# A change to a kernel

A Trainium2 kernel in raw Bass. Each change is traced through the code before it is run; then its result is given, and at the end why.

## The inputs

From the reference program:

~~~python
kernel_name = 'mk_decoder_preln_d2_seqx_r8_2d64e8'
~~~

The reference program's inputs, by name, type and shape:

~~~text
x: float32 [32, 64, 128]
ctx_512: float32 [32, 64, 64]
itok_BxS2xS_0_7: int32 [32, 64, 64]
L0_attn_wq: float32 [128, 128]
L0_attn_bq: float32 [128]
L0_attn_wk: float32 [128, 128]
L0_attn_bk: float32 [128]
L0_attn_wv: float32 [128, 128]
L0_attn_bv: float32 [128]
L0_attn_wo: float32 [128, 128]
L0_attn_bo: float32 [128]
L0_xattn_Wq: float32 [128, 1024]
L0_xattn_Wk: float32 [64, 1024]
L0_xattn_Wv: float32 [64, 1024]
L0_xattn_Wo: float32 [1024, 128]
L0_xattn_bo: float32 [128]
L0_ffn_W1: float32 [128, 32]
L0_ffn_b1: float32 [32]
L0_ffn_W2: float32 [32, 8]
L0_ffn_b2: float32 [8]
L0_ffn_Wa: float32 [8, 128, 512]
L0_ffn_Wb: float32 [8, 512, 128]
L1_attn_Wq: float32 [128, 128]
L1_attn_Wk: float32 [128, 128]
L1_attn_Wv: float32 [128, 128]
L1_attn_Wo: float32 [128, 128]
L1_attn_norm_w: float32 [16]
L1_xattn_proj_in: float32 [8, 256, 128]
L1_xattn_proj_out: float32 [8, 128, 256]
L1_ffn_Wr: float32 [128, 16]
L1_ffn_br: float32 [16]
L1_ffn_W1: float32 [16, 128, 512]
L1_ffn_W3: float32 [16, 128, 512]
L1_ffn_W2: float32 [16, 512, 128]
L1_ffn_gamma: float32 [16, 128]
L1_ffn_beta: float32 [16, 128]
~~~

## The kernel

This version passes the check below. Parts that the changes do not touch are left out, as marked.

~~~python
from contextlib import ExitStack
import numpy as np
import concourse.bass as bass
from concourse import mybir
from concourse.alu_op_type import AluOpType as ALU
ACT = mybir.ActivationFunctionType
AX = mybir.AxisListType
F32 = mybir.dt.float32
I32 = mybir.dt.int32
U32 = mybir.dt.uint32
F32R = mybir.dt.float32r
B, S, D = 32, 64, 128
P = 128
T = B * S // P
EPS = 1e-5
H0, DH0 = 16, 8
HX, DX = 16, 64
CD = 64
JX = HX * CD // P
E0, F0, K0, R0 = 8, 512, 3, 32
H1, D1 = 8, 16
EX, FX = 8, 256
E1, F1, K1 = 16, 512, 2
SLOTS = (K1 * B * S + E1 * (P - 1)) // P + 1
CAP = T * P
SPARE_ROW = E1 * CAP
IDLE = K1 * B * S
CONST_WIDTHS = [P, P + H0, H1, P, P, E1, SLOTS, E1, K1 * T, 1]
G = 4
class Signal:
    def __init__(self, sem, base, per=1, unit=1, credit=0):
        self.sem, self.base, self.per, self.unit, self.credit = sem, base, per, unit, credit
        self.item, self.k = None, 0
    def did(self, instruction, n):
        self.item, self.k = n, self.k + 1 if n == self.item else 1
        assert self.k <= self.per
        instruction.then_inc(self.sem, self.unit)
        return self.at(n, self.k)
    def did_after(self, engine, n, *marks):
        after(engine, *marks)
        engine.sem_inc(self.sem, self.unit)
    def at(self, n, k=None):
        if n < -self.credit:
            return None
        return self, n, (self.per if k is None else k)
class Line(Signal):
    def __init__(self, sem, unit=1):
        super().__init__(sem, 0, 1, unit)
        self.count = 0
    def did(self, instruction):
        self.count += 1
        return super().did(instruction, Item(self.count - 1))
    def all(self):
        return self.at(Item(self.count - 1))
class Alternating:
    def __init__(self, even, odd):
        self.pair = even, odd
    def did(self, instruction, n):
        return self.pair[n.c % 2].did(instruction, n.half())
    def at(self, n):
        return self.pair[n.c % 2].at(n.half())
class Signals:
    def __init__(self, nc, ctx):
        self.nc, self.ctx, self.made, self.used = nc, ctx, {}, {}
    def new(self, count, per=1, unit=1, credit=0, queue="own"):
        kept = self.made.setdefault((unit, queue), [])
        k = self.used.setdefault((unit, queue), 0)
        if k == len(kept):
            kept.append([self.ctx.enter_context(self.nc.semaphore(f"{queue}_{unit}_{k}")), 0])
        self.used[(unit, queue)] = k + 1
        if credit:
            self.nc.vector.sem_inc(kept[k][0], credit * per * unit)
        base = kept[k][1] + credit * per * unit
        kept[k][1] = base + count * per * unit
        return Signal(kept[k][0], base, per, unit, credit)
    def alternating(self, count, per=1, queue="own"):
        return Alternating(self.new(-(-count // 2), per, 16, queue=queue), self.new(count // 2, per, 16, queue=queue))
    def recycle(self):
        self.used = {}
class Item:
    def __init__(self, c, i=None, scale=0):
        self.c, self.i, self.scale = c, i, scale
    def __sub__(self, d):
        return Item(self.c - d, self.i, self.scale)
    def __add__(self, d):
        return self - -d
    def upto(self, last):
        return self if self.i is not None else Item(min(self.c, last))
    def half(self):
        return Item(self.c // 2, self.i, self.scale // 2)
    def __lt__(self, other):
        return self.c < other
    def __eq__(self, other):
        return other is not None and self.c == other.c and self.i is other.i
    def times(self, a, b=0):
        return self.c * a + b if self.i is None else self.i * (self.scale * a) + (self.c * a + b)
def after(engine, *marks):
    latest = {}
    for signal, n, k in filter(None, marks):
        reached = n.c * signal.per + k
        if signal not in latest or reached > latest[signal][0]:
            latest[signal] = reached, n
    for signal, (reached, n) in latest.items():
        u = signal.unit
        engine.wait_ge(signal.sem, n.times(signal.per * u, (reached - n.c * signal.per) * u + signal.base))
def exact_product(nc, out, lhsT, rhs):
    (lhsT, lhsT_low), (rhs, rhs_low) = ([x.bitcast(F32R) for x in pair] for pair in (lhsT, rhs))
    nc.tensor.matmul(out, lhsT, rhs, start=True, stop=False)
    nc.tensor.matmul(out, lhsT_low, rhs, start=False, stop=False)
    return nc.tensor.matmul(out, lhsT, rhs_low, start=False, stop=True)
def pipeline(nc, count, steps):
    depth = max(lag for lag, _ in steps)
    def at(m, parity, low=0, high=None):
        for lag, step in steps:
            if high is None or low <= m.c - lag < high:
                step(m - lag, (parity - lag) % 2)
    start = depth + 2
    passes = max(0, count - start) // 2
    for m in range(start):
        at(Item(m), m % 2, 0, count)
    if passes:
        with nc.Fori(0, passes) as i:
            for u in range(2):
                at(Item(start + u, i, 2), (start + u) % 2)
    for m in range(start + 2 * passes, count + depth):
        at(Item(m), m % 2, 0, count)
def build(nc, a, out, stages=6):
    a = dict(a)
    a["routes_w"] = nc.dram_tensor("routes_w", (B, E0), F32, kind="Internal").ap()
    a["routed_rows"] = nc.dram_tensor("routed_rows", (SPARE_ROW + P, D + 1), F32, kind="Internal").ap()
    a["answers"] = nc.dram_tensor("answers", (IDLE + SLOTS * P, D), F32, kind="Internal").ap()
    ctx = ExitStack()
    with ctx:
        def sem(name):
            return ctx.enter_context(nc.semaphore(name))
        def sb(name, shape, dt=F32, at=None):
            return (at or ctx).enter_context(nc.sbuf_tensor(name, shape, dt))
        def twice(name, shape, dt=F32, at=None):
            return [sb(f"{name}{u}", shape, dt, at) for u in range(2)]
        PE, DVE, ACTE, POOL, SP = nc.tensor, nc.vector, nc.scalar, nc.gpsimd, nc.sync
# ... lines 141 to 143 left out
        bank = [ctx.enter_context(nc.psum_tensor(f"bank{k}", [P, 512], F32)) for k in range(8)]
        pe_line, dve_line, act_line, pool_line, sp_line = (Line(sem(f"{n}_line")) for n in ("pe", "dve", "act", "pool", "sp"))
        spare = sem("spare")
        def apart(engine, *marks):
            after(engine, *marks)
            engine.sem_inc(spare)
        def stage_end(keep=False):
            ends = [line.did(engine.drain()) for engine, line in
                    ((PE, pe_line), (DVE, dve_line), (ACTE, act_line), (POOL, pool_line))]
            for engine in (PE, DVE, ACTE, POOL, SP):
                after(engine, *ends)
            if not keep:
                signals.recycle()
        def chain(*instructions):
            for make in instructions:
                done = dve_line.did(make())
                after(DVE, done)
            return done
        def fill(dst, value):
            after(POOL, pool_line.all() if pool_line.count else None)
            return pool_line.did(nc.gpsimd.memset(dst, value))
        def loads(name):
            return Line(sem(name), 16)
        def load(line, dst, src, queue=SP):
            return line.did(queue.dma_start(dst, src))
        def row(src, parts=P):
            return src.rearrange("(o n) -> o n", o=1).to_broadcast([parts, src.shape[0]])
        X = sb("X", [P, T, D])
        HT = sb("HT", [P, T, P])
        consts = sb("consts", [P, a["consts"].shape[1]])
        at = iter(np.cumsum([0] + CONST_WIDTHS).tolist())
        ident, same_head0, head_of1, causal, before, ids, slot_start, first_rows, places_of, idle_place = (
            consts[:, c:c + w] for c, w in zip(at, CONST_WIDTHS))
        neghalf = sb("neghalf", [P, H1])
        hT = twice("hT", [P, P])
        o_tok, oT = twice("o_tok", [P, D]), twice("oT", [P, P])
        norm_sets = [tuple(twice(f"{name}_{k}_", [P, w]) for name, w in (("h", D), ("stat", 6), ("mv", 2), ("ve", 1), ("rstd", 1)))
                     for k in range(2)]
        pad_row = sb("pad_row", [P, D + 1])
        pooled = sb("pooled", [P, B])
        narrow_mem = sb("narrow_mem", [P, 2 * E0 * F0])
        wza = narrow_mem[:, 0:E0 * F0].rearrange("p (e f) -> p e f", e=E0)
        wzb = narrow_mem[:, E0 * F0:].rearrange("p (e c d) -> p e c d", e=E0, d=D)
        assert 2 * E0 * F0 == E1 * F1
        w2e = narrow_mem[:].rearrange("p (e d) -> p e d", d=D)
        ZONE_PART = E0 * F0 // T
        wpi, wpo = sb("wpi", [P, EX, FX]), sb("wpo", [P, EX, FX // P, D])
        rw1, rw2, rb1, rb2 = sb("rw1", [P, R0]), sb("rw2", [R0, E0]), sb("rb1", [R0, 1]), sb("rb2", [B, E0])
        wqk1, wv1, wo1, nw1 = sb("wqk1", [P, 2, D]), sb("wv1", [P, D]), sb("wo1", [P, D]), sb("nw1", [P, 1])
        wr, br = sb("wr", [P, E1]), sb("br", [P, E1])
        r_ld, a_ld, t_ld = loads("router_loaded"), loads("causal_weights_loaded"), loads("router1_loaded")
        first_ld, zones_ld, ens_ld = loads("first_loaded"), loads("zone_weights_loaded"), loads("ensemble_weights_loaded")
        experts_ld, narrow_ld = loads("expert_weights_loaded"), loads("expert_second_weights_loaded")
        chosen = sb("chosen", [P, T, S], I32)
        weight = sb("weight", [P, T, CD])
        picked, gate = sb("picked", [P, G, S]), sb("gate", [P, T, EX])
        ghid = twice("ghid", [P, F0 // P, G * P])
        g_ld = loads("gates_loaded")
        wz = ExitStack()
        wza_high, wza_low, HT_low0 = sb("wza_high", [P, E0 * F0], at=wz), sb("wza_low", [P, E0 * F0], at=wz), sb("HT_low0", [P, T, P], at=wz)
        out_st, padded = loads("stored"), loads("rows_padded")
        x_view = a["x"].rearrange("b s d -> (b s) d").rearrange("(t p) d -> p t d", p=P)
        load(first_ld, X[:], x_view)
        load(first_ld, consts[:], a["consts"])
        neghalf_set = fill(neghalf[:], -0.5)
        def splitter(src, high, low):
            rounded, lowered = new(T), new(T)
            def step(n, u):
                m = rounded.did(v.tensor_copy(high(n).bitcast(F32R), src(n)), n)
                after(POOL, m)
                lowered.did(nc.gpsimd.tensor_tensor(low(n).bitcast(F32R), src(n), high(n), ALU.subtract), n)
            return step
        class Norm:
            def __init__(self, turn_bank, keep=None, pool_step=None, count=T, buffers=0, sharing=None, credit=0,
                         h_of=None, hT_of=None, low=None, sums=None):
                self.turn, self.pool_step, self.sharing = turn_bank, pool_step, sharing or (lambda n: None)
                self.low, self.sums = low, sums
                if low is not None:
                    self.lowered = new(count, 2 if sums is not None else 1)
                self.hT_of = hT_of or (lambda n, u: hT[u][:] if keep is None else keep[:, n.times(1), :])
                self.h_of = h_of or (lambda n, u: norm_sets[buffers][0][u][:])
                _, self.stat, self.mv, self.ve, self.rstd = norm_sets[buffers]
                self.stats, self.root, self.normed = new(count, 3, credit=credit), new(count, credit=credit), new(count, credit=credit)
                self.turned, self.moved = new(count, credit=credit), new(count, credit=credit)
                self.added = new(count, credit=credit) if pool_step else None
            def moments(self, n, u, *ready):
                apart(DVE, *ready, self.normed.at(n - 2), self.stats.at(n - 2))
                self.stats.did(v.bn_stats(self.stat[u][:], X[:, n.times(1), :]), n)
            def gather(self, n, u):
                apart(DVE, self.stats.at(n, 1), self.normed.at(n - 2))
                self.stats.did(v.bn_aggr(self.mv[u][:], self.stat[u][:]), n)
            def invert(self, n, u):
                after(DVE, self.stats.at(n, 2), self.root.at(n - 2))
                done = self.stats.did(v.tensor_scalar(self.ve[u][:], self.mv[u][:, 1:2], EPS, None, ALU.add), n)
                after(POOL, done, self.normed.at(n - 2))
                self.root.did(nc.gpsimd.tensor_tensor(self.rstd[u][:], self.ve[u][:], neghalf[:, 0:1], ALU.pow), n)
            def begin(self, n, u, *ready):
                self.moments(n, u, *ready)
                self.gather(n, u)
                self.invert(n, u)
            def finish(self, n, u, *read, free=None):
                after(DVE, free, self.root.at(n), self.stats.at(n), self.turned.at(n - 2), self.added.at(n - 2) if self.added else None)
                x, h = X[:, n.times(1), :], self.h_of(n, u)
                normed = self.normed.did(v.tensor_scalar(h, x, self.mv[u][:, 0:1], self.rstd[u][:, 0:1],
                                                         ALU.subtract, ALU.mult), n)
                if self.added:
                    after(POOL, normed)
                    self.added.did(self.pool_step(n, u, x, h), n)
                after(PE, normed, self.moved.at(n - 1), self.sharing(n), self.lowered.at(n - 1) if self.low is not None else None)
                turned = self.turned.did(nc.tensor.transpose(self.turn, h, ident), n)
                after(ACTE, turned, *read)
                dst = self.hT_of(n, u)
                self.moved.did(nc.scalar.activation(dst.bitcast(F32R) if self.low is not None else dst, self.turn, ACT.Copy), n)
            def lower(self, n, u):
                after(DVE, self.moved.at(n))
                self.lowered.did(v.tensor_tensor(self.low[:, n.times(1), :].bitcast(F32R), self.turn, self.hT_of(n, u), ALU.subtract), n)
                if self.sums is not None:
                    self.lowered.did(v.tensor_reduce(self.sums[:, bass.ds(n.times(2), 2)],
                                                     self.turn.rearrange("p (b n) -> p b n", b=2), AX.X, ALU.add), n)
        w1 = ExitStack()
        wq0, wkv0, wo0 = sb("wq0", [P, D], at=w1), sb("wkv0", [P, 2 * D], at=w1), sb("wo0", [P, D], at=w1)
        bq0, bkv0, bo0 = sb("bq0", [P, 1], at=w1), sb("bkv0", [P, 2 * D], at=w1), sb("bo0", [P, D], at=w1)
        load(first_ld, wq0[:], a["L0_attn_wq"])
        load(first_ld, wkv0[:, 0:D], a["L0_attn_wk"])
        load(first_ld, wkv0[:, D:2 * D], a["L0_attn_wv"])
        load(first_ld, wo0[:], a["L0_attn_wo"], ACTE)
        load(first_ld, bq0[:], a["L0_attn_bq"].rearrange("(n o) -> n o", o=1), ACTE)
        load(first_ld, bkv0[:, 0:D], row(a["L0_attn_bk"]), ACTE)
        load(first_ld, bkv0[:, D:2 * D], row(a["L0_attn_bv"]), ACTE)
        load(first_ld, bo0[:], row(a["L0_attn_bo"]), ACTE)
        wqk = sb("wqk", [P, JX, P], at=w1)
        wvo = sb("wvo", [P, JX, D], at=w1)
        box = sb("box", [P, D], at=w1)
        q_exps, q_pos, qf, k_exps, k_pos, kf = (twice(n, [P, P], at=w1) for n in ("q_exps", "q_pos", "qf", "k_exps", "k_pos", "kf"))
        kvb = twice("kvb", [P, 2 * D + H0], at=w1)
        kvsum = twice("kvsum", [P, 2, D + H0], at=w1)
        den = twice("den", [P, H0], at=w1)
        w1a = ExitStack()
        wqT = sb("wqT", [P, JX, P], at=w1a)
        wkT = sb("wkT", [P, JX, P], at=w1a)
        wvT = sb("wvT", [P, JX, P], at=w1a)
        wox = sb("wox", [P, JX, D], at=w1a)
        cx_ld = loads("cross_weights_loaded")
        fill(wkT[:], 0.0)
        zeroed = fill(wvT[:], 0.0)
        load(cx_ld, wqT[:], a["L0_xattn_WqT"].rearrange("(j p) n -> p j n", p=P))
        load(cx_ld, wox[:], a["L0_xattn_Wo"].rearrange("(j p) n -> p j n", p=P))
        load(cx_ld, box[:], row(a["L0_xattn_bo"]))
        after(SP, zeroed)
        for w, name in ((wkT, "L0_xattn_WkT"), (wvT, "L0_xattn_WvT")):
            src = a[name].rearrange("(j g p) n -> g p j n", g=2, p=DX)
            for g in range(2):
                load(cx_ld, w[g * DX:(g + 1) * DX, :, g * CD:(g + 1) * CD], src[g])
        load(r_ld, rw1[:], a["L0_ffn_W1"])
        load(r_ld, rw2[:], a["L0_ffn_W2"])
        load(r_ld, rb1[:], a["L0_ffn_b1"].rearrange("(n o) -> n o", o=1))
        load(r_ld, rb2[:], row(a["L0_ffn_b2"], B))
        load(a_ld, wqk1[:, 0, :], a["L1_attn_WqT"])
        load(a_ld, wqk1[:, 1, :], a["L1_attn_WkT"])
        load(a_ld, wv1[:], a["L1_attn_WvT"])
        load(a_ld, wo1[:], a["L1_attn_WoT"])
        for k in range(H1):
            load(a_ld, nw1[k * D1:(k + 1) * D1, :], a["L1_attn_norm_w"].rearrange("(n o) -> n o", o=1))
        load(t_ld, wr[:], a["L1_ffn_Wr"])
        load(t_ld, br[:], row(a["L1_ffn_br"]))
        load(zones_ld, wza, a["L0_ffn_Wa"].rearrange("e d f -> d e f"))
        load(zones_ld, wzb.rearrange("p e c d -> p (e c) d"), a["L0_ffn_Wb"].rearrange("e (c p) d -> p (e c) d", p=P))
        load(ens_ld, wpi[:], a["proj_inT"])
        load(ens_ld, wpo[:].rearrange("p e c i -> p (e c) i"), a["proj_outT"].rearrange("e (c p) i -> p (e c) i", p=P))
        for u in range(2):
            fill(kvb[u][:, 2 * D:], 1.0)
        for engine in (PE, DVE, ACTE, POOL):
            after(engine, pool_line.all(), first_ld.all())
        norm = Norm(bank[0][:, 0:P], pool_step=lambda n, u, x, h: nc.gpsimd.tensor_tensor(x, x, bo0[:], ALU.add))
        made, q_read, biased, k_read, q_mapped, k_mapped = new(T, 2), new(T, 2), new(T), new(T, 2), new(T), new(T)
        sums_made, sums_masked, applied, divided = new(T, 2), new(T, 2), new(T), new(T, 3)
        o_turned, o_moved, projected, streamed = new(T), new(T), new(T), new(T)
        sum_banks = bank[3], bank[7]
        def attn_project(n, u):
            after(PE, norm.moved.at(n), q_read.at(n - 1), biased.at(n - 1))
            made.did(nc.tensor.matmul(bank[1][:, 0:P], wq0[:], hT[u][:], start=True, stop=True), n)
            made.did(nc.tensor.matmul(bank[2][:, 0:2 * D], hT[u][:], wkv0[:], start=True, stop=True), n)
        def attn_exps(n, u):
            after(ACTE, made.at(n, 1), q_mapped.at(n - 2))
            q_read.did(nc.scalar.activation(q_exps[u][:], bank[1][:, 0:P], ACT.Exp, bias=bq0[:, 0:1]), n)
            q_read.did(nc.scalar.activation(q_pos[u][:], bank[1][:, 0:P], ACT.Relu, bias=bq0[:, 0:1]), n)
            after(DVE, made.at(n), k_read.at(n - 2), sums_made.at(n - 2))
            m = biased.did(v.tensor_tensor(kvb[u][:, 0:2 * D], bank[2][:, 0:2 * D], bkv0[:], ALU.add), n)
            after(ACTE, m, k_mapped.at(n - 2))
            k_read.did(nc.scalar.activation(k_exps[u][:], kvb[u][:, 0:D], ACT.Exp), n)
            k_read.did(nc.scalar.activation(k_pos[u][:], kvb[u][:, 0:D], ACT.Relu), n)
        def attn_map(n, u):
            for mapped, read, exps, pos, dst, before_ in ((q_mapped, q_read.at(n), q_exps, q_pos, qf, applied.at(n - 2)),
                                                          (k_mapped, k_read.at(n), k_exps, k_pos, kf, sums_made.at(n - 2))):
                after(DVE, read, before_)
                mapped.did(v.scalar_tensor_tensor(out=dst[u][:], in0=exps[u][:], scalar=1.0, in1=pos[u][:],
                                                  op0=ALU.min, op1=ALU.add), n)
        def attn_sums(n, u):
            after(PE, k_mapped.at(n), biased.at(n), sums_masked.at(n - 1))
            for b in range(2):
                rows = slice(b * S, b * S + S)
                sums_made.did(nc.tensor.matmul(sum_banks[b][:, 0:D + H0], kf[u][rows, :], kvb[u][rows, D:], start=True, stop=True), n)
        def attn_mask(n, u):
            after(DVE, sums_made.at(n), applied.at(n - 2))
            for b in range(2):
                sums_masked.did(v.tensor_tensor(kvsum[u][:, b, :], sum_banks[b][:, 0:D + H0], same_head0, ALU.mult), n)
        def attn_apply(n, u):
            after(PE, sums_masked.at(n), q_mapped.at(n), divided.at(n - 1))
            for b in range(2):
                m = nc.tensor.matmul(bank[4][b * S:b * S + S, 0:D + H0], qf[u][:, b * S:b * S + S], kvsum[u][:, b, :],
                                     start=True, stop=True)
            applied.did(m, n)
        def attn_guard(n, u):
            after(DVE, applied.at(n), divided.at(n - 2), o_turned.at(n - 2))
            divided.did(v.tensor_scalar(den[u][:], bank[4][:, D:D + H0], 1e-6, None, ALU.add), n)
        def attn_invert(n, u):
            after(DVE, divided.at(n, 1))
            divided.did(v.reciprocal(den[u][:], den[u][:]), n)
        def attn_divide(n, u):
            after(DVE, divided.at(n, 2))
            divided.did(v.tensor_tensor(
                o_tok[u][:].rearrange("p (h e) -> p h e", h=H0), bank[4][:, 0:D].rearrange("p (h e) -> p h e", h=H0),
                den[u][:].unsqueeze(2).to_broadcast([P, H0, DH0]), ALU.mult), n)
        def attn_turn(n, u):
            after(PE, divided.at(n), o_moved.at(n - 1))
            m = o_turned.did(nc.tensor.transpose(bank[5][:, 0:P], o_tok[u][:], ident), n)
            after(ACTE, m, projected.at(n - 2))
            o_moved.did(nc.scalar.activation(oT[u][:], bank[5][:, 0:P], ACT.Copy), n)
        def attn_out(n, u):
            after(PE, o_moved.at(n), streamed.at(n - 1))
            projected.did(nc.tensor.matmul(bank[6][:, 0:P], oT[u][:], wo0[:], start=True, stop=True), n)
        def attn_stream(n, u):
            after(DVE, projected.at(n), norm.added.at(n))
            x = X[:, n.times(1), :]
            streamed.did(v.tensor_tensor(x, x, bank[6][:, 0:P], ALU.add), n)
        nc.scalar.preload_act_table(ACT.Exp)
        pipeline(nc, T, [(4, attn_sums), (5, attn_apply), (1, lambda n, u: norm.finish(n, u, made.at(n - 2))), (2, attn_project), (7, attn_out), (6, attn_turn), (0, norm.moments), (4, attn_mask), (0, norm.gather),(5, attn_guard),  (0, norm.invert),(5, attn_invert),  (3, attn_map), (5, attn_divide),  (2, attn_exps), (7, attn_stream)])
        stage_end()
        after(PE, cx_ld.all())
        for j in range(JX):
            quarter = slice((j % 4) * P, (j % 4 + 1) * P)
            nc.tensor.matmul(bank[j // 4][:, quarter], wqT[:, j, :], wkT[:, j, :], start=True, stop=True)
            m = nc.tensor.matmul(bank[2 + j // 4][:, quarter], wvT[:, j, :], wox[:, j, :], start=True, stop=True)
        m = pe_line.did(m)
        after(DVE, m)
        after(ACTE, m)
        for k in range(2):
            fours = slice(4 * k, 4 * k + 4)
            dve_line.did(v.tensor_copy(wqk[:, fours, :], bank[k][:].rearrange("p (j n) -> p j n", j=4)))
            act_line.did(nc.scalar.activation(wvo[:, fours, :], bank[2 + k][:].rearrange("p (j n) -> p j n", j=4), ACT.Copy))
        stage_end()
        w1a.close()
        if stages >= 2:
            w2 = ExitStack()
            qx = twice("qx", [P, JX, P], at=w2)
            pr = twice("pr", [P, HX, S], at=w2)
            prT = twice("prT", [P, JX, P], at=w2)
            ov = twice("ov", [P, JX, P], at=w2)
            ctxT = twice("ctxT", [P, 2, P], at=w2)
            ctxd = twice("ctxd", [P, 2, P], at=w2)
            top, tot = twice("top", [P, HX], at=w2), twice("tot", [P, HX], at=w2)
            for u in range(2):
                fill(ctxT[u][:], 0.0)
                fill(ctxd[u][:], 0.0)
            after(SP, pool_line.all())
            keys_in, vals_in = signals.alternating(T, 2, "keys"), signals.alternating(T, 2, "keys")
            norm = Norm(bank[6][:, 0:P], pool_step=lambda n, u, x, h: nc.gpsimd.tensor_tensor(x, x, box[:], ALU.add),
                        sharing=lambda n: zone_norm.lowered.at(n - ZONE_LAG))
            zone_norm = Norm(bank[6][:, P:2 * P], keep=HT, buffers=1, sharing=lambda n: norm.moved.at((n + (ZONE_LAG - 1)).upto(T - 1)),
                             pool_step=lambda n, u, x, h: nc.gpsimd.tensor_tensor(x, x, h, ALU.add), low=HT_low0, sums=pooled)
            ZONE_LAG = 5
            queried, q_moved = new(T, 2), new(T, 2)
            scored, shifted, raised = new(T, 2), new(T, 4), new(T, 2)
            summed, shared = new(T, 4), new(T, 2)
            p_turned, p_moved, mixed, mix_moved = new(T, 2), new(T, 2), new(T, 2), new(T, 2)
            projected, streamed = new(T), new(T)
            def keys_load(n, u):
                after(SP, scored.at(n - 2))
                for g in range(2):
                    d = slice(g * S, (g + 1) * S)
                    keys_in.did(SP.dma_start(ctxT[u][d, :, d], a["ctxT"][bass.ds(n.times(2), 2)].rearrange("b c m -> c b m")), n)
            def values_load(n, u):
                after(SP, mixed.at(n - 2))
                for g in range(2):
                    d = slice(g * S, (g + 1) * S)
                    vals_in.did(SP.dma_start(ctxd[u][d, :, d], a["ctx_512"][bass.ds(n.times(2), 2)].rearrange("b m c -> m b c")), n)
            def cross_query(n, u):
                after(PE, norm.moved.at(n), q_moved.at(n - 1))
                for k in range(2):
                    for j in range(4):
                        m = nc.tensor.matmul(bank[k][:, j * P:(j + 1) * P], wqk[:, 4 * k + j, :], hT[u][:], start=True, stop=True)
                    m = queried.did(m, n)
                    after(ACTE, m, scored.at(n - 2))
                    q_moved.did(nc.scalar.activation(qx[u][:, 4 * k:4 * k + 4, :], bank[k][:].rearrange("p (j n) -> p j n", j=4), ACT.Copy), n)
            def cross_score(n, u):
                after(PE, q_moved.at(n), keys_in.at(n), shifted.at(n - 1))
                for k in range(2):
                    for j in range(4):
                        for b in range(2):
                            m = nc.tensor.matmul(bank[2 + k][b * S:(b + 1) * S, j * P:(j + 1) * P],
                                                 qx[u][:, 4 * k + j, b * S:(b + 1) * S], ctxT[u][:, b, :], start=True, stop=True)
                    heads = slice(8 * k, 8 * k + 8)
                    s = bank[2 + k][:].rearrange("p (h m) -> p h m", h=8)
                    after(DVE, scored.did(m, n), p_turned.at(n - 2))
# ... lines 448 to 452 left out
            def cross_share(n, u):
                for k in range(2):
                    heads = slice(8 * k, 8 * k + 8)
                    after(DVE, raised.at(n, k + 1), shared.at(n - 2))
                    after(DVE, summed.did(v.tensor_reduce(tot[u][:, heads], pr[u][:, heads, :], AX.X, ALU.add), n))
                    m = summed.did(v.reciprocal(tot[u][:, heads], tot[u][:, heads]), n)
                    after(POOL, m)
                    shared.did(nc.gpsimd.tensor_tensor(pr[u][:, heads, :], pr[u][:, heads, :],
                                                       tot[u][:, heads].unsqueeze(2).to_broadcast([P, 8, S]), ALU.mult), n)
            def cross_turn(n, u):
                for k in range(2):
                    after(PE, shared.at(n, k + 1), mix_moved.at(n - 1))
                    for j in range(4 * k, 4 * k + 4):
                        m = nc.tensor.transpose(bank[4 + k][:, (j % 4) * P:(j % 4 + 1) * P],
                                                pr[u][:, 2 * j:2 * j + 2, :].rearrange("p h m -> p (h m)"), ident)
                    after(ACTE, p_turned.did(m, n), mixed.at(n - 2))
                    p_moved.did(nc.scalar.activation(prT[u][:, 4 * k:4 * k + 4, :],
                                                     bank[4 + k][:].rearrange("p (j n) -> p j n", j=4), ACT.Copy), n)
            def cross_mix(n, u):
                after(PE, p_moved.at(n), vals_in.at(n))
                for b in range(2):
                    m = mixed.did(nc.tensor.matmul(bank[4 + b][:], ctxd[u][:, b, :], prT[u][:, :, b * S:(b + 1) * S],
                                                   start=True, stop=True), n)
                    after(ACTE, m, projected.at(n - 2))
                    mix_moved.did(nc.scalar.activation(ov[u][:, :, b * S:(b + 1) * S],
                                                       bank[4 + b][:].rearrange("p (j n) -> p j n", j=JX), ACT.Copy), n)
            def cross_out(n, u):
                after(PE, mix_moved.at(n), streamed.at(n - 1))
                for j in range(JX):
                    m = nc.tensor.matmul(bank[7][:, 0:D], ov[u][:, j, :], wvo[:, j, :], start=(j == 0), stop=(j == JX - 1))
                after(DVE, projected.did(m, n), norm.added.at(n))
                x = X[:, n.times(1), :]
                streamed.did(v.tensor_tensor(x, x, bank[7][:, 0:D], ALU.add), n)
            for engine in (DVE, POOL):
                after(engine, zones_ld.all())
            zone_part = lambda w: lambda n: w[:, bass.ds(n.times(ZONE_PART), ZONE_PART)]
            split_weights = splitter(*map(zone_part, (narrow_mem[:, 0:E0 * F0], wza_high, wza_low)))
            pipeline(nc, T, [(0, keys_load), (2, values_load), (3, cross_turn),
                             (1, lambda n, u: norm.finish(n, u, queried.at(n - 2))), (ZONE_LAG, zone_norm.finish),
                             (0, norm.moments), (4, lambda n, u: zone_norm.moments(n, u, streamed.at(n))),
                             (0, norm.gather), (4, zone_norm.gather), (0, norm.invert), (4, zone_norm.invert),
                             (2, cross_score), (2, cross_share), (3, cross_mix), (1, cross_query), (ZONE_LAG, zone_norm.lower),
                             (0, split_weights), (3, cross_out)])
# ... lines 496 to 498 left out
        def experts(count, chunks, w_up, w_up_low, tokens_low, w_down, hid, gate, gelu, beside=None, behind=None, gated=None):
# ... lines 500 to 502 left out
            widened = new(total, chunks)
            by_act = new(total, chunks if gelu else chunks // 2, credit=back)
            by_dve = None if gelu else new(total, chunks // 2, credit=back)
            narrowed, streamed = new(total), new(total, G, credit=2)
            after(DVE, gated)
            def widen(g, e, n):
                tokens, low = (t[:, bass.ds(g * G, G), :] for t in (HT, tokens_low))
                for c in range(chunks):
                    up = ups[(e * chunks + c) % len(ups)]
                    act_reads = bool(gelu) or c % 2 == 0
                    after(PE, (by_act if act_reads else by_dve).at(n - back, c + 1 if gelu else None))
                    m = widened.did(exact_product(nc, up[:], [w[:, e, c * P:(c + 1) * P] for w in (w_up, w_up_low)], (tokens, low)), n)
                    dst = hid[e % 2][:, c, :]
                    if act_reads:
                        after(ACTE, m)
                        by_act.did(nc.scalar.activation(dst, up[:], gelu or ACT.Relu), n)
                    else:
                        after(DVE, m)
                        by_dve.did(v.tensor_scalar(dst, up[:], 0.0, None, ALU.max), n)
            def narrow(g, e, n):
                after(PE, by_act.at(n), None if gelu else by_dve.at(n), streamed.at(n - 2))
                o = outs[e % 2]
                for j in range(G):
# ... lines 526 to 533 left out
            def group(g, item):
                for e in range(count + 1):
                    if e < count:
                        widen(g, e, item(e))
                    if e > 0:
                        narrow(g, e - 1, item(e - 1))
                    if e < count:
                        yield e
            if behind is None:
                with nc.Fori(0, T // G) as g:
                    for e in group(g, lambda e: Item(e, g, count)):
                        if beside:
                            beside(g, e, Item(e, g, count))
                return
            for e in group(0, Item):
                pass
            with nc.Fori(0, T // G - 1) as i:
                for e in group(i + 1, lambda e: Item(e + count, i, count)):
                    behind(e, Item(0, i, 1), streamed.at(Item(count - 1, i, count)))
            for e in range(count):
                behind(e, Item(T // G - 1), streamed.at(Item(total - 1)))
        load(g_ld, chosen[:], a["itok_tokens"].rearrange("(t p) k -> p t k", p=P))
        load(g_ld, weight[:], a["ctx_tokens"].rearrange("(t p) k -> p t k", p=P))
        if stages >= 3:
            w3 = ExitStack()
            sent, routes_ld = loads("routes_sent"), loads("routes_loaded")
            rh, prob, one = sb("rh", [R0, B], at=w3), sb("prob", [B, E0], at=w3), sb("one", [B, 1], at=w3)
            best, best_atf = sb("best", [B, 8], at=w3), sb("best_atf", [B, 8], at=w3)
# ... lines 562 to 566 left out
            pad_made = chain(lambda: v.tensor_copy(pad_row[:, D:], idle_place))
            after(PE, r_ld.all())
            m = pe_line.did(nc.tensor.matmul(bank[6][0:R0, 0:B], rw1[:], pooled[:], start=True, stop=True))
            after(ACTE, m, r_ld.all())
            m = act_line.did(nc.scalar.activation(rh[:], bank[6][0:R0, 0:B], ACT.Tanh, bias=rb1[:, 0:1], scale=1.0 / S))
            after(PE, m)
            m = pe_line.did(nc.tensor.matmul(bank[7][0:B, 0:E0], rh[:], rw2[:], start=True, stop=True))
            after(DVE, m, r_ld.all())
            m = chain(lambda: v.tensor_tensor(prob[:], bank[7][0:B, 0:E0], rb2[:], ALU.add),
                      lambda: v.tensor_reduce(one[:], prob[:], AX.X, ALU.max),
# ... lines 577 to 589 left out
            for k in range(K0):
                dst = zone_b if k == 0 else picked0
                m = chain(lambda: v.tensor_scalar(dst[:], ids[0:B, 0:E0], best_atf[:, k:k + 1], best[:, k:k + 1],
                                                  ALU.is_equal, ALU.mult))
# ... lines 594 to 596 left out
            load(sent, a["routes_w"], zone_b[:])
            after(SP, sent.all())
            for g in range(2):
                load(routes_ld, zone_w[g * S:(g + 1) * S, :, :],
# ... lines 601 to 604 left out
        if stages >= 3:
            after(DVE, g_ld.all())
            after(PE, zones_ld.all())
            assert E0 == EX
            gates = new(T // G * E0, 2, credit=1)
            def make_gate(g, e, n):
                tiles = bass.ds(g * G, G)
                after(DVE, gates.at(n - 1))
                after(DVE, gates.did(v.scalar_tensor_tensor(out=picked[:], in0=chosen[:, tiles, :], scalar=float(e),
                                                            in1=weight[:, tiles, :], op0=ALU.is_equal, op1=ALU.mult), n))
                gates.did(v.tensor_reduce(gate[:, tiles, e:e + 1], picked[:], AX.X, ALU.add), n)
            wza_high, wza_low = (w[:].rearrange("p (e f) -> p e f", e=E0) for w in (wza_high, wza_low))
            experts(E0, F0 // P, wza_high, wza_low, HT_low0, wzb, ghid, zone_w, ACT.Gelu_apprx_tanh, make_gate, gated=routes_ld.all())
            stage_end()
            w3.close()
            wz.close()
        w13 = sb("w13", [P, E1, 2 * F1])
        wpi_high, wpi_low = sb("wpi_high", [P, EX, FX]), sb("wpi_low", [P, EX, FX])
        HT_low1 = sb("HT_low1", [P, T, P])
        rows = sb("rows", [P, G, K1, D + 1])
        lg, eqs, both = sb("lg", [P, G, E1]), sb("eqs", [P, G, E1]), sb("both", [P, G, E1])
        hots = [sb(f"hot{k}", [P, G, E1]) for k in range(K1)]
        earlier = sb("earlier", [P, G + 1, E1])
        tops, rk = sb("tops", [P, K1, G]), sb("rk", [P, K1, G])
        row_at = sb("row_at", [P, K1, G], U32)
        place = sb("place", [P, G, E1])
        shares = sb("shares", [P, K1, T])
        next_row = sb("next_row", [P, E1])
        rid, ones = sb("rid", [P, E1]), sb("ones", [P, P])
        hT4 = sb("hT4", [P, G, P])
        size, end, gap, size_i = sb("size", [1, E1]), sb("end", [1, E1]), sb("gap", [1, E1]), sb("size_i", [1, E1], I32)
        slot_ef, slot_rf = sb("slot_ef", [1, SLOTS]), sb("slot_rf", [1, SLOTS])
        slot_e, slot_row = sb("slot_e", [1, SLOTS], U32), sb("slot_row", [1, SLOTS], U32)
        if stages >= 3:
            load(narrow_ld, w2e, a["L1_ffn_W2"].rearrange("e (c p) d -> p (e c) d", p=P))
            load(experts_ld, w13[:, :, 0:F1], a["L1_ffn_W1"].rearrange("e d f -> d e f"))
            load(experts_ld, w13[:, :, F1:], a["L1_ffn_W3"].rearrange("e d f -> d e f"))
        if stages >= 4:
# ... lines 643 to 649 left out
            for u in range(2):
                fill(v1[u][:], 1.0)
            after(DVE, a_ld.all())
            m = chain(lambda: v.tensor_scalar(wo1[:], wo1[:], nw1[:, 0:1], None, ALU.mult))
            for engine in (PE, ACTE, DVE):
                after(engine, a_ld.all(), pool_line.all(), m)
            W17 = H1 * (D1 + 1)
            PER_BANK = 3
            norm = Norm(bank[0][:, 0:P], sharing=lambda n: ens_norm.lowered.at(n - ENS_LAG))
            ens_norm = Norm(bank[0][:, P:2 * P], keep=HT, buffers=1, sharing=lambda n: norm.moved.at((n + (ENS_LAG - 1)).upto(T - 1)),
                            low=HT_low1)
            ENS_LAG = 9
# ... lines 662 to 666 left out
            def causal_project(n, u):
                after(PE, norm.moved.at(n), qkv_moved.at(n - 1))
                nc.tensor.matmul(bank[1][:, 0:P], wqk1[:, 0, :], hT[u][:], start=True, stop=True)
                nc.tensor.matmul(bank[1][:, P:2 * P], wqk1[:, 1, :], hT[u][:], start=True, stop=True)
# ... lines 671 to 674 left out
                qkv_moved.did(nc.scalar.activation(v1[u][:, :, 0:D1], bank[1][:, 2 * P:3 * P].rearrange("p (h d) -> p h d", h=H1),
                                                   ACT.Copy), n)
                after(POOL, q, scored.at(n - 2))
                spread.did(nc.gpsimd.tensor_tensor(qh[u], qT[u][:].unsqueeze(1).to_broadcast([P, H1, P]),
                                                   head_of1.unsqueeze(2).to_broadcast([P, H1, P]), ALU.mult), n)
            def causal_score(n, u):
                after(PE, spread.at(n), qkv_moved.at(n), masked.at(n - 1))
                for k in range(2):
                    scored.did(nc.tensor.matmul(bank[2 + k][:], kT[u][:], qh[u][:, 4 * k:4 * k + 4, :].rearrange("p h n -> p (h n)"),
                                                start=True, stop=True), n)
            def causal_mask(k):
                def step(n, u):
                    after(DVE, scored.at(n, k + 1), mixed.at(n - 2))
                    masked.did(v.tensor_tensor(sm[u][:, 4 * k:4 * k + 4, :], bank[2 + k][:].rearrange("p (h n) -> p h n", h=4),
                                               causal.unsqueeze(1).to_broadcast([P, 4, P]), ALU.mult), n)
                return step
            places = [(bank[4 + hd // PER_BANK], hd % PER_BANK) for hd in range(H1)]
            def causal_mix(n, u):
                after(PE, masked.at(n), taken.at(n - 1))
                for hd, (bk, r) in enumerate(places):
                    m = nc.tensor.matmul(bk[:, r * W17:(r + 1) * W17], sm[u][:, hd, :], v1[u][:].rearrange("p h d -> p (h d)"),
                                         start=True, stop=True)
                mixed.did(m, n)
            def causal_take(n, u):
                after(DVE, mixed.at(n), divided.at(n - 2))
                for hd, (bk, r) in enumerate(places):
                    c = r * W17 + hd * (D1 + 1)
                    taken.did(v.tensor_copy(o17[u][:, hd, :], bk[:, c:c + D1 + 1]), n)
            def causal_divide(k):
                def step(n, u):
                    row_sum = o17[u][:, :, D1]
                    if k == 0:
                        after(DVE, taken.at(n), normed.at(n - 2))
                    else:
                        after(DVE, divided.at(n, k), o_turned.at(n - 2) if k == 3 else None)
                    make = (
                        lambda: v.scalar_tensor_tensor(out=dn[u][:], in0=row_sum, scalar=-1.0, in1=row_sum, op0=ALU.mult, op1=ALU.max),
# ... lines 712 to 719 left out
            def causal_root(n, u):
                after(POOL, divided.at(n))
                rooted.did(nc.gpsimd.tensor_tensor(dn[u][:], dn[u][:], neghalf[:, 0:H1], ALU.pow), n)
            def causal_turn(n, u):
                after(DVE, rooted.at(n))
                m = normed.did(v.tensor_tensor(on[u][:], on[u][:], dn[u][:].unsqueeze(2).to_broadcast([P, H1, D1]), ALU.mult), n)
                after(PE, m, streamed.at(n - 1))
                m = o_turned.did(nc.tensor.transpose(bank[7][:, 0:P], on[u][:].rearrange("p h d -> p (h d)"), ident), n)
                after(ACTE, m, projected.at(n - 2))
                o_moved.did(nc.scalar.activation(oT[u][:], bank[7][:, 0:P], ACT.Copy), n)
            def causal_out(n, u):
                after(PE, o_moved.at(n))
                projected.did(nc.tensor.matmul(bank[7][:, P:2 * P], oT[u][:], wo1[:], start=True, stop=True), n)
            def causal_stream(n, u):
                after(DVE, projected.at(n))
                x = X[:, n.times(1), :]
                streamed.did(v.tensor_tensor(x, x, bank[7][:, P:2 * P], ALU.add), n)
            ENS_PART = EX * FX // T
            for engine in (DVE, POOL):
                after(engine, ens_ld.all())
            ens_part = lambda w: lambda n: w[:].rearrange("p e f -> p (e f)")[:, bass.ds(n.times(ENS_PART), ENS_PART)]
            split_weights = splitter(*map(ens_part, (wpi, wpi_high, wpi_low)))
            pipeline(nc, T, [(4, causal_mix), (7, causal_turn), (1, lambda n, u: norm.finish(n, u, qkv_made.at(n - 2))), (ENS_LAG, ens_norm.finish), (3, causal_score), (0, norm.moments), (8, lambda n, u: ens_norm.moments(n, u, streamed.at(n))), (5, causal_divide(0)), (0, norm.gather), (8, ens_norm.gather), (5, causal_divide(1)), (0, norm.invert), (5, causal_divide(2)), (8, ens_norm.invert), (5, causal_divide(3)), (4, causal_take), (5, causal_divide(4)), (3, causal_mask(0)), (5, causal_divide(5)), (3, causal_mask(1)), (5, causal_divide(6)), (7, causal_out), (2, causal_project), (5, causal_root), (7, causal_stream), (0, split_weights), (ENS_LAG, ens_norm.lower)])
            stage_end()
            w4.close()
        if stages >= 5:
            after(PE, ens_ld.all())
            nc.scalar.preload_act_table(ACT.Relu)
            GROUPS = T // G
# ... lines 749 to 767 left out
            def tiles_of(g):
                return bass.ds(g.times(G), G)
# ... lines 770 to 808 left out
            LOGIT, SOFTMAX, CHOICES, SHARE, PLACING = range(5)
            def route(g, part, *marks):
                marks += (routed.at(g, reached[part - 1]) if part else routed.at(g - 1)),
                for make in routing(g)[part]:
                    after(DVE, *marks)
                    marks = (routed.did(make(), g),)
            def tile(g, t):
                return Item(g.c * G + t, g.i, g.scale * G)
            def norm_begin(g, t, ready=None):
                norm.begin(tile(g, t), t % 2, ready)
            def norm_finish(g, t):
                n = tile(g, t)
                norm.finish(n, t % 2, scored.at(g - 1), free=rows_free.at(g - 1))
            def second_row(g, t):
                after(ACTE, norm.normed.at(tile(g, t)), rows_free.at(g - 1))
                copied.did(nc.scalar.activation(rows[:, t, 1, 0:D], rows[:, t, 0, 0:D], ACT.Copy), g)
            def score(g, t):
                after(PE, norm.moved.at(tile(g, t)), routed.at(g - 1))
                m = nc.tensor.matmul(bank[6][:, t * E1:(t + 1) * E1], hT4[:, t, :], wr[:], start=True, stop=True)
                if t == G - 1:
                    scored.did(m, g)
            def rank(g):
                after(PE, routed.at(g, reached[CHOICES]))
                nc.tensor.matmul(flat(counts), ones[:], flat(earlier[:]), start=True, stop=False)
                m = nc.tensor.matmul(flat(ranks), before, flat(both[:]), start=False, stop=True)
                ranked.did(m, g)
            def send(g, t):
                for k in range(K1):
                    rows_sent.did(nc.gpsimd.indirect_dma_start(
                        a["routed_rows"], bass.IndirectOffsetOnAxis(ap=row_at[:, k, t:t + 1], axis=0), rows[:, t, k, :], None), g)
# ... lines 839 to 899 left out
        if stages >= 6:
# ... lines 901 to 914 left out
            expert = {}
            def number_of(engine, table, n, last):
                return engine.value_load(table[0:1, bass.ds(n.times(1), 1)], min_val=0, max_val=last)
            def slot_load(n, u):
                first = number_of(SP, slot_row, n, SPARE_ROW)
                apart(SP, x_turned.at(n - 2))
                apart(SP, noted.at(n - 2))
                rows_in.did(SP.dma_start(xg[u][:], a["routed_rows"][bass.ds(first, P), :]), n)
            def slot_affine(n, u):
                e = number_of(SP, slot_e, n, E1 - 1)
                after(SP, scaled.at(n - 2))
                affine_in.did(SP.dma_start(gb[u][:], a["gamma_beta"][bass.ds(e, 1), :].to_broadcast([P, 2 * D])), n)
            def slot_turn(n, u):
                after(PE, rows_in.at(n), x_moved.at(n - 1))
                m = x_turned.did(nc.tensor.transpose(bank[7][:, 0:P], xg[u][:, 0:D], ident), n)
                after(ACTE, m, widened.at(n - 2))
                x_moved.did(nc.scalar.activation(hT[u][:], bank[7][:, 0:P], ACT.Copy), n)
            def slot_note(n, u):
                now = bass.ds(n.times(1), 1)
                after(DVE, rows_in.at(n), noted.at(n - 2))
                m = noted.did(v.scalar_tensor_tensor(out=aside[u][:], in0=xg[u][:, D:], scalar=float(IDLE), in1=slot_start[:, now],
                                                     op0=ALU.is_ge, op1=ALU.mult), n)
                after(DVE, m)
                noted.did(v.tensor_tensor(places[:, now], aside[u][:], xg[u][:, D:], ALU.add), n)
            def slot_address(n, u):
                after(DVE, noted.at(n), answered.at(n - 2))
                addressed.did(v.tensor_copy(answer_at[u][:], places[:, bass.ds(n.times(1), 1)]), n)
# ... lines 942 to 951 left out
            def slot_turn_hidden(n, u):
                after(PE, product.at(n), p_moved.at(n - 1))
                for c in range(F1 // P):
                    m = nc.tensor.transpose(bank[4][:, c * P:(c + 1) * P], silu[u][:, c * P:(c + 1) * P], ident)
                after(ACTE, p_turned.did(m, n), narrowed.at(n - 2))
                p_moved.did(nc.scalar.activation(prodT[u], bank[4][:].rearrange("p (c n) -> p c n", c=F1 // P), ACT.Copy), n)
            def slot_expert(step):
                def load_number(n, u):
                    expert[step] = number_of(PE, slot_e, n, E1 - 1)
                return load_number
            def slot_narrow(n, u):
                e = expert["narrow"]
                after(PE, p_moved.at(n), normed.at(n - 2))
                y = bank[5 + u][:, 0:D]
                for c in range(F1 // P):
                    m = nc.tensor.matmul(y, prodT[u][:, c, :], w2e[:, e * (F1 // P) + c, :], start=(c == 0), stop=(c == F1 // P - 1))
                narrowed.did(m, n)
            def slot_moments(n, u):
                y = bank[5 + u][:, 0:D]
                apart(DVE, narrowed.at(n))
                apart(DVE, moments.did(v.bn_stats(stat[u][:], y), n))
                after(DVE, moments.did(v.bn_aggr(mv[u][:], stat[u][:]), n))
                m = moments.did(v.tensor_scalar(ve[u][:], mv[u][:, 1:2], EPS, None, ALU.add), n)
                after(POOL, m)
                rooted.did(nc.gpsimd.tensor_tensor(rstd[u][:], ve[u][:], neghalf[:, 0:1], ALU.pow), n)
# ... lines 977 to 1016 left out
def constants():
    r, c = np.arange(P)[:, None], np.arange(P)[None, :]
    masks = [r == c, np.concatenate([r // DH0 == c // DH0, r // DH0 == c[:, :H0]], axis=1), r // D1 == c[:, :H1],
             (r // S == c // S) & (c >= r), r < c,
             c[:, :E1] + 0 * r, P * c[:, :SLOTS] + 0 * r, CAP * c[:, :E1] + 0 * r,
             K1 * (P * (c[:, :K1 * T] // K1) + r) + c[:, :K1 * T] % K1, IDLE + r]
    return np.concatenate([m.astype(np.float32) for m in masks], axis=1)
# ... lines 1024 to 1037 left out
def kernel(**inputs):
    import concourse.bacc as bacc
    from concourse.bass_utils import run_bass_kernel_spmd
    arrays = lay_out(inputs)
    nc = bacc.Bacc("TRN2", target_bir_lowering=False, num_devices=1)
    args = {n: nc.dram_tensor(f"in_{n}", v.shape, mybir.dt.from_np(v.dtype), kind="ExternalInput").ap()
            for n, v in arrays.items()}
    build(nc, args, nc.dram_tensor("out_x", (B, S, D), F32, kind="ExternalOutput").ap())
    r = run_bass_kernel_spmd(nc, [{f"in_{n}": v for n, v in arrays.items()}], core_ids=[0])
    return r.results[0]["out_x"]
~~~

## The check

Each version is built for the chip and then run in the instruction-level simulator with its race detector on. The run must end, and the outputs must be finite and agree with the reference within bounds. A version can fail by a data race, a semaphore race, a deadlock, NaN or inf, wrong values, a read of memory that it has not written, or a refusal by the build. The simulator fills memory that was never written with NaN and refuses most reads of bytes that still belong to an earlier tile.

## Change 1, to the kernel above

~~~diff
--- before.py
+++ after.py
@@ -21,7 +21,7 @@
 H1, D1 = 8, 16
 EX, FX = 8, 256
 E1, F1, K1 = 16, 512, 2
-SLOTS = (K1 * B * S + E1 * (P - 1)) // P + 1
+SLOTS = (K1 * B * S + E1 * (P - 1)) // P
 CAP = T * P
 SPARE_ROW = E1 * CAP
 IDLE = K1 * B * S
@@ -203,8 +203,13 @@
         wza_high, wza_low, HT_low0 = sb("wza_high", [P, E0 * F0], at=wz), sb("wza_low", [P, E0 * F0], at=wz), sb("HT_low0", [P, T, P], at=wz)
         out_st, padded = loads("stored"), loads("rows_padded")
         x_view = a["x"].rearrange("b s d -> (b s) d").rearrange("(t p) d -> p t d", p=P)
-        load(first_ld, X[:], x_view)
-        load(first_ld, consts[:], a["consts"])
+        PARTS = 4
+        x_ld = [loads(f"x_loaded{k}") for k in range(PARTS)]
+        for k in range(PARTS):
+            part = slice(k * T // PARTS, (k + 1) * T // PARTS)
+            load(x_ld[k], X[:, part, :], x_view[:, part, :])
+            if k == 0:
+                load(first_ld, consts[:], a["consts"])
         neghalf_set = fill(neghalf[:], -0.5)
         def splitter(src, high, low):
             rounded, lowered = new(T), new(T)
@@ -312,13 +317,18 @@
         load(ens_ld, wpo[:].rearrange("p e c i -> p (e c) i"), a["proj_outT"].rearrange("e (c p) i -> p (e c) i", p=P))
         for u in range(2):
             fill(kvb[u][:, 2 * D:], 1.0)
-        for engine in (PE, DVE, ACTE, POOL):
+        for engine in (PE, ACTE):
             after(engine, pool_line.all(), first_ld.all())
+        after(POOL, pool_line.all())
+        after(DVE, pool_line.all())
         norm = Norm(bank[0][:, 0:P], pool_step=lambda n, u, x, h: nc.gpsimd.tensor_tensor(x, x, bo0[:], ALU.add))
         made, q_read, biased, k_read, q_mapped, k_mapped = new(T, 2), new(T, 2), new(T), new(T, 2), new(T), new(T)
         sums_made, sums_masked, applied, divided = new(T, 2), new(T, 2), new(T), new(T, 3)
         o_turned, o_moved, projected, streamed = new(T), new(T), new(T), new(T)
         sum_banks = bank[3], bank[7]
+        def attn_moments(n, u):
+            parts = x_ld[:n.c * PARTS // T + 1] if n.i is None else x_ld
+            norm.moments(n, u, *(line.all() for line in parts))
         def attn_project(n, u):
             after(PE, norm.moved.at(n), q_read.at(n - 1), biased.at(n - 1))
             made.did(nc.tensor.matmul(bank[1][:, 0:P], wq0[:], hT[u][:], start=True, stop=True), n)
@@ -327,7 +337,7 @@
             after(ACTE, made.at(n, 1), q_mapped.at(n - 2))
             q_read.did(nc.scalar.activation(q_exps[u][:], bank[1][:, 0:P], ACT.Exp, bias=bq0[:, 0:1]), n)
             q_read.did(nc.scalar.activation(q_pos[u][:], bank[1][:, 0:P], ACT.Relu, bias=bq0[:, 0:1]), n)
-            after(DVE, made.at(n), k_read.at(n - 2), sums_made.at(n - 2))
+            after(DVE, made.at(n), k_read.at(n - 2), sums_made.at(n - 2), first_ld.all() if n == Item(0) else None)
             m = biased.did(v.tensor_tensor(kvb[u][:, 0:2 * D], bank[2][:, 0:2 * D], bkv0[:], ALU.add), n)
             after(ACTE, m, k_mapped.at(n - 2))
             k_read.did(nc.scalar.activation(k_exps[u][:], kvb[u][:, 0:D], ACT.Exp), n)
@@ -377,7 +387,7 @@
             x = X[:, n.times(1), :]
             streamed.did(v.tensor_tensor(x, x, bank[6][:, 0:P], ALU.add), n)
         nc.scalar.preload_act_table(ACT.Exp)
-        pipeline(nc, T, [(4, attn_sums), (5, attn_apply), (1, lambda n, u: norm.finish(n, u, made.at(n - 2))), (2, attn_project), (7, attn_out), (6, attn_turn), (0, norm.moments), (4, attn_mask), (0, norm.gather),(5, attn_guard),  (0, norm.invert),(5, attn_invert),  (3, attn_map), (5, attn_divide),  (2, attn_exps), (7, attn_stream)])
+        pipeline(nc, T, [(4, attn_sums), (5, attn_apply), (1, lambda n, u: norm.finish(n, u, made.at(n - 2))), (2, attn_project), (7, attn_out), (6, attn_turn), (0, attn_moments), (4, attn_mask), (0, norm.gather),(5, attn_guard),  (0, norm.invert),(5, attn_invert),  (3, attn_map), (5, attn_divide),  (2, attn_exps), (7, attn_stream)])
         stage_end()
         after(PE, cx_ld.all())
         for j in range(JX):
~~~

### Trace

1. The hunks in order.
 - `SLOTS` drops its `+ 1`. It sizes `consts`, `slot_start`, `answers`, `slot_ef/rf`, `slot_e`, `slot_row` and the slot pipeline.
 - The `X` load becomes four loads on four new semaphores `x_loaded0..3`, with `consts` still on `first_ld`, issued after part 0.
 - PE and ACTE keep `after(engine, pool_line.all(), first_ld.all())`. POOL and DVE now wait only on `pool_line.all()`.
 - `attn_moments` wraps `norm.moments` with waits on the parts of `X`.
 - `attn_exps` gives DVE `first_ld.all()` at item 0.
 - The pipeline list uses `attn_moments`.

2. `SLOTS`: 2·32·64 = 4096 and 16·127 = 2032, which sum to 6128. Then 6128 // 128 = 47, where it was 48. Do 47 slots always suffice? The need is the sum over 16 experts of ceil(n_e/128) with total 4096. That is at most 6128/128 = 47.875, so as an integer at most 47. The count suffices.
 - Idle places are `IDLE + r` plus `P * slot`, at most 4096 + 127 + 128·46 = 10111. `answers` has 4096 + 47·128 = 10112 rows, so they stay inside.
 - `constants()` uses `c[:, :SLOTS]` and `CONST_WIDTHS` uses the same name, so the columns agree.

3. Does an odd count upset the slot pipeline? `alternating(47)` gives 24 even and 23 odd items, matching items 0..46. In `pipeline`, `start + 2 * passes` has the parity of `start`, and the tail uses `m % 2`. Buffers and semaphores keep alternating. The users in `slot_finish` and `slot_widen` are left out and carry no finding.

4. `X` parts: T = 16, so part k is tiles 4k..4k+3, and the slices 0:4, 4:8, 8:12 and 12:16 cover all of it. Each `Line` has one load of unit 16. `all()` is `at(Item(0))`, and `after` waits for 0·16 + 16 = 16, the full increment that the Trainium skill's DMA page requires. Each semaphore has a single DMA, so no other transfer can fill the count.

5. `attn_moments` by trips: depth 7, `start` 9, `passes` = (16−9)//2 = 3.
 - At m = 0, `x_ld[:1]` covers tiles 0..3.
 - At m = 4, `[:2]`.
 - At m = 8, 8·4//16 + 1 = 3, so part 2 covers tiles 8..11.
 - In the loop (m = 9..14), `n.i` is not None and all four are waited for.
 - The tail, m = 15, gives `[:4]`.

 DVE therefore has each tile's load behind it before `bn_stats`. The `apart` call passes these marks through `after`, which keys by signal object, so four distinct waits result. This holds.

6. `first_ld` now counts consts, three SP weights and five ACTE loads: 9 loads, full value 144. `first_ld.all()` is evaluated after all of them are issued, so PE and ACTE wait for 144. PE's uses of `ident`, `wq0` and `wkv0` are covered, and so is ACTE's use of `bq0`.

7. DVE and the constants: which DVE instruction first reads something of `first_ld`? At m = 0 and 1 DVE runs moments, gather, invert and finish(0), which read `X`, `stat`, `mv` and `rstd`. At m = 2 it runs finish(1), moments(2), gather and invert, and then `attn_exps(0)`. There `n == Item(0)` is true (c = 0, i None on both), so DVE waits for 144 before `kvb = bank[2] + bkv0`. In the loop `self.i is other.i` is false, which is harmless. `attn_mask(0)`, reading `same_head0`, comes at m = 4, after that wait. DVE is covered.

8. POOL: what does it read from `first_ld`? The norm is built with `pool_step=lambda n, u, x, h: nc.gpsimd.tensor_tensor(x, x, bo0[:], ALU.add)`. `bo0` is written by `load(first_ld, bo0[:], row(a["L0_attn_bo"]), ACTE)`, the last DMA of the ACTE queue. Its completion is visible only through `first_ld`. POOL's own waits before the first `added` are:
 - `after(POOL, pool_line.all())`, memsets only;
 - in invert(0), `after(POOL, done, self.normed.at(n - 2))`, where `done` is stats(0) and `normed.at(-2)` is None;
 - in finish(0), `after(POOL, normed)`.

 None names `first_ld`.

9. Does `normed(0)` bring the load with it through DVE? DVE issues it at m = 1 after `free` (None), `root.at(0)`, `stats.at(0)`, `turned.at(-2)` None and `added.at(-2)` None. Behind those lie only `x_ld[0]`, `pool_line` and POOL's own root(0). DVE's `first_ld` wait sits in `attn_exps(0)` at m = 2, later in program order. PE and ACTE have waited, but nothing DVE or POOL waits on at this point comes from them.
 - For n = 1, finish(1) at m = 2 stands before `attn_exps(0)` in the list (lag 1 is third, lag 2 near the end), and `turned.at(-1)` is None. It too is unordered.
 - From n = 2, finish waits on `turned.at(0)`, which PE did after `first_ld`, so later items are ordered.

 So two GpSimd adds read all of `bo0` while nothing orders them against the DMA writing it.

10. Could the queues order it anyway? `x_ld[0]` is on SP and `bo0` on ACTE. The DMA page of the Trainium skill says that nothing but the completion semaphore orders a DMA for its readers, and that issuing queues share engines and interleave. So `x_loaded0` reaching 16 says nothing about `bo0`. In the passing code the POOL entry in the loop closed this with `first_ld.all()`; the change removed exactly that.

11. Other POOL reads in this stage: `neghalf` comes from POOL's own fill, covered by `pool_line.all()`. `x` for tile 0 is ordered through `normed` after `x_ld[0]`. Later stages follow `stage_end`, where every engine has the ends of PE and ACTE behind it. Only `bo0` is exposed.

12. Weighing: the slot count, the `X` split and the DVE wait hold. The POOL reads of `bo0` for tiles 0 and 1 have no ordering path from their load, on every schedule. If the DMA happened to be late, the bytes would also be unwritten NaN, but that depends on timing. The missing order does not, and the race detector is expected to report it. The forecast is a data race on `bo0` in the first attention stage.

Verdict before the run: it fails with a data race (chance of passing: 4 in 100).

### Result

The version read memory that it had not written, or went out of bounds.

~~~text
RuntimeError: Attempt to read data for sbuf tensor bo0 (id: 65) accessed memory that's uninitialized
~~~

## Trying a fix

Steps 8 and 9 found this: the message's `bo0` (id 65) is the operand of the POOL `pool_step`, run before its load landed. The repair must make POOL wait for `first_ld.all()`; placing it at item 0's add leaves the earlier `ALU.pow` free of it.

~~~diff
--- before.py
+++ after.py
@@ -322,5 +322,8 @@
         after(POOL, pool_line.all())
         after(DVE, pool_line.all())
-        norm = Norm(bank[0][:, 0:P], pool_step=lambda n, u, x, h: nc.gpsimd.tensor_tensor(x, x, bo0[:], ALU.add))
+        def attn_bias(n, u, x, h):
+            after(POOL, first_ld.all() if n == Item(0) else None)
+            return nc.gpsimd.tensor_tensor(x, x, bo0[:], ALU.add)
+        norm = Norm(bank[0][:, 0:P], pool_step=attn_bias)
         made, q_read, biased, k_read, q_mapped, k_mapped = new(T, 2), new(T, 2), new(T), new(T, 2), new(T), new(T)
         sums_made, sums_masked, applied, divided = new(T, 2), new(T, 2), new(T), new(T, 3)
~~~

POOL now waits for all nine loads on `first_ld` before the first read of `bo0`, and program order carries that wait to every later add. The loads do not depend on POOL's adds, so no deadlock arises. DVE, PE and ACTE already wait before their own first uses. The remaining risk is a fault in the left-out slot code with 47 slots, which the early stop hid; the printed arithmetic supports that count. Chance of passing: 88 in 100.

The patched version passed the check.

The run confirms that POOL's wait at item 0 removes the fault and that the rest of the change, with 47 slots, passes alongside it; the patched version was not run on a chip. The patch cures the fault. POOL's later work in that stage, item 1's `ALU.pow` included, now also stands behind `first_ld`. No other printed place needs mending.

## Why change 1 failed

The deciding rule comes from the DMA page of the Trainium skill: data is known to have landed only at the full completion count, here 9·16 = 144 on `first_ld`. Before the change, POOL's entry in the start-up loop waited for the full count of `first_ld`, then 10·16 = 160 with the load of `X` on it. A chip would be exposed to the missing wait too: the add could take stale SBUF bytes into the residual stream, with timing deciding.

The trace in hindsight. Steps 8 to 10 reached the true cause. Step 12 went wrong in its forecast: "the race detector is expected to report it". It assumed that an unordered pair is reported as a race before a read of unwritten bytes is refused. The load's place made an early read plausible: `bo0` is the last of five ACTE loads, a row spread over all partitions, while `x_ld[0]` is the first DMA on SP and holds only a quarter of `X`. Nothing had written `bo0` before its load, so a read that comes early meets unwritten bytes. How long the Pool fills delay the add, through `pool_line.all()`, was never weighed.

The other counts hold on a recount: 47 slots, 10112 rows, 144, three passes, and 1, 2, 3 and 4 parts waited for. The patched version keeps `SLOTS` at 47 and passed, which agrees with step 2. The trace named no second fault, and the run showed none.

To carry over. When a start-up wait is narrowed per engine, list every operand that engine reads, and check each has a path from its own load's full count. Where the missing order is on a first load, ask whether the read comes before the data lands, since the simulator may then report unwritten memory and not a race.
